# A change to a kernel

A Trainium2 kernel in Tile. Each change is traced through the code before it is run; then its result is given, and at the end why.

## The inputs

The reference program's inputs, by name, type and shape:

~~~text
x: float32 [625, 512]
src: int32 [20625]
dst: int32 [20625]
edge_type_4: int32 [20625]
edge_weight: float32 [20625]
L0_gnn_W_self: float32 [512, 512]
L0_gnn_b_self: float32 [512]
L0_gnn_W_rel: float32 [4, 512, 512]
L0_gnn_b_rel: float32 [4, 512]
L0_gnn_ln1_g: float32 [512]
L0_gnn_ln1_b: float32 [512]
L0_gnn_ln2_g: float32 [512]
L0_gnn_ln2_b: float32 [512]
L0_gnn_W_ffn1: float32 [512, 1024]
L0_gnn_b_ffn1: float32 [1024]
L0_gnn_W_ffn2: float32 [1024, 512]
L0_gnn_b_ffn2: float32 [512]
~~~

## The kernel

This version passes the check below. Parts that the changes do not touch are left out, as marked.

~~~python
from contextlib import ExitStack
import math
import concourse.bass as bass
import concourse.tile as tile
from concourse import mybir
from concourse.masks import make_identity
from concourse._compat import with_exitstack
F32 = mybir.dt.float32
F32R = mybir.dt.float32r
I32 = mybir.dt.int32
BF16 = mybir.dt.bfloat16
AF = mybir.ActivationFunctionType
ALU = mybir.AluOpType
P = 128
EG = 3
class EdgePlan:
    def __init__(self, n_nodes, n_tiles, n_free, nb):
# ... lines 18 to 21 left out
        self.window = []
        for j in range(n_tiles):
            lo = max((n for n in range(n_nodes) if edge_of(n, 1) <= j * P), default=0)
            hi = min((n for n in range(n_nodes) if edge_of(n, -1) > j * P + P - 1), default=n_nodes)
# ... lines 26 to 28 left out
        self.first = [b * P - (self.gap if b > 1 else 0) for b in range(nb)]
        self.size = [P - (self.gap if b == 1 else 0) for b in range(nb)]
        inner = [j for j in range(n_tiles) if set(self.blocks_of(j)) <= set(range(1, nb - 1))]
        self.group0, self.groups = inner[0], len(inner) // EG
        for j in range(self.group0, self.group0 + EG * self.groups, EG):
            self.window[j:j + EG] = [(self.window[j][0], self.window[j + EG - 1][1])] * EG
        self.s1, self.s8 = round(P / per_node), round(8 * P / per_node)
        starts = [self.s8 * (j // 8) + self.s1 * (j % 8) for j in range(n_tiles)]
        self.base = min(w[0] - s for w, s in zip(self.window, starts))
        self.width = max(w[1] - s for w, s in zip(self.window, starts)) - self.base
        self.starts = [s + self.base for s in starts]
        self.blocks = [self.blocks_of(j) for j in range(n_tiles)]
        self.window = [(self.row(lo), self.row(hi - 1) + 1) for lo, hi in self.window]
    def blocks_of(self, j):
        lo, hi = self.window[j]
        return list(range(self.row(lo) // P, self.row(hi - 1) // P + 1))
    def row(self, node):
        return node + (self.gap if node >= self.gap_at else 0)
class Plan:
# ... lines 48 to 50 left out
    def __init__(self, buffers):
        self.buffers, self.ops = dict(buffers), []
    def op(self, engine, us, fn, after=(), take=(), give=(), lag=0.08, rank=None, order=False):
        o = Plan.Op()
        o.engine, o.us, o.fn, o.take, o.give, o.lag, o.rank = engine, us, fn, list(take), list(give), lag, rank
        if engine == "PE":
            o.lag = max(lag, Plan.BEHIND)
        o.after = [(a, a.us if order and a.engine == engine else a.us + (0.0 if a.engine == engine == "PE" else a.lag))
                   for a in after if a is not None]
        o.n, o.at, o.nexts = len(self.ops), None, []
        for a, _ in o.after:
            a.nexts.append(o)
        self.ops.append(o)
        return o
    def emit(self):
        for o in reversed(self.ops):
            o.tail = o.us + o.lag + max((b.tail for b in o.nexts), default=0.0)
        order = self.times()
        for o in order:
            if o.fn:
                o.fn()
    def times(self):
        left, order, t = list(self.ops), [], 0.0
        free, buffers, back = {"POOL": 0.5}, dict(self.buffers), []
        key = lambda o: (o.rank if o.rank else (4, -o.tail), o.n)
        while left:
# ... lines 77 to 80 left out
            for o in left:
                if free.get(o.engine, 0.0) > t + 1e-6 or any(buffers[k] < o.take.count(k) for k in o.take):
                    continue
                if any(a.at is None or a.at + d > t + 1e-6 for a, d in o.after):
                    continue
                if o.engine not in can or key(o) < key(can[o.engine]):
                    can[o.engine] = o
            for o in can.values():
                if any(buffers[k] < o.take.count(k) for k in o.take):
                    continue
                o.at = t
                for k in o.take:
                    buffers[k] -= 1
                back += [(t + o.us + o.lag, k) for k in o.give]
                free[o.engine] = t + o.us
                left.remove(o)
                order.append(o)
            if not can:
                times = [e[0] for e in back] + list(free.values())
                times += [max(a.at + d for a, d in o.after) for o in left
                          if o.after and all(a.at is not None for a, _ in o.after)]
                t = min(x for x in times if x > t + 1e-6)
        return order
@with_exitstack
def gnn_layer(ctx, tc, x, edges, edge_groups, w_self, w_rel, w_ffn1, w_ffn2, rows_in, bf1_in, out, n_edges):
    nc = tc.nc
    N, D = out.shape
    R = w_rel.shape[0]
    F = w_ffn1.shape[1]
    NT = edges.shape[2]
    NB = -(-N // P)
    NP = NB * P
    KD = D // P
    KF = F // P
# ... lines 115 to 117 left out
    NC = R * NB
    HOTS = 4
    OUTER = (0, NB - 1)
    tiles_of = {b: [j for j in range(NT) if plan[j] == [b]] for b in OUTER}
    outer = [(b, tiles_of[b][0], len(tiles_of[b])) for b in OUTER]
    def window(b, j):
        return max(ep.window[j][0], b * P), min(ep.window[j][1], (b + 1) * P)
    PE, DVE, ACT = mybir.EngineType.PE, mybir.EngineType.DVE, mybir.EngineType.Activation
    const = ctx.enter_context(tc.tile_pool(name="const", bufs=1))
    work = ctx.enter_context(tc.tile_pool(name="work", bufs=2))
    dram = ctx.enter_context(tc.tile_pool(name="dram", bufs=1, space=bass.MemoryType.DRAM))
# ... lines 129 to 134 stand in the diff
    brel_bc = early.tile([P, R * D], F32, name="brel_bc")
    rows = const.tile([P, 6 * D], F32, name="rows")
    ed = const.tile([P, 4, NT], I32, name="ed")
    ws_sb = const.tile([P, KD, D], F32, name="ws_sb")
    bf1 = const.tile([P, KF], F32, name="bf1")
    w1_sb = const.tile([P, KD, F], F32, name="w1_sb")
    w2_sb = const.tile([P, KF, D], F32, name="w2_sb")
    def load_x(b0, b1):
        nc.sync.dma_start(xs[:, b0:b1, :], x[ep.first[b0]:ep.first[b0] + (b1 - b0) * P, :].rearrange("(b p) d -> p b d", p=P))
    def load_wr(r, ks=((0, KD),)):
        wr_sb.setdefault(r, None)
        if wr_sb[r] is None:
            wr_sb[r] = early.tile([P, KD, D], F32, tag="wr", name=f"wr_{r}", bufs=2)
        for k0, k1 in ks:
            nc.sync.dma_start(wr_sb[r][:, k0:k1, :],
                              w_rel[r, k0 * P:k1 * P, :].rearrange("(k p) n -> p k n", p=P))
    wr_sb = {}
    def load_rows(to, n0, n1):
        nc.sync.dma_start(to, bass.AP(tensor=rows_in.tensor, offset=rows_in.offset + n0,
                                      ap=[[0, P], [1, n1 - n0]]))
# ... lines 155 to 186 left out
    GROUP0, GROUPS = ep.group0, ep.groups
    INNER = NB - len(OUTER)
# ... lines 189 to 198 left out
    before = const.tile([P, P], F32, name="before")
# ... lines 200 to 224 left out
    def turn(in_, name, n=KD):
        p = ps.tile([P, KD, P], F32, tag="ps", name=f"tp_{name}")
# ... lines 227 to 229 left out
    def transposed(dest, in_, name):
        n = dest.shape[1]
        nc.scalar.copy(dest, turn(in_, name, n)[:, :n, :])
    z = const.tile([P, NB, D], F32, name="z")
    hT = [const.tile([P, KD, P], F32, tag="T", name=f"hT_{b}", bufs=NB) for b in range(NB)]
# ... lines 235 to 251 left out
    KEPT = 5
    kept = {}
    def table_rows(r, i, between=None):
        p = ps.tile([P, D], F32, tag="ps", name=f"pt_{r}_{i}")
        for k in range(KD):
            if k == KD // 2 and between:
                between()
            nc.tensor.matmul(p, hT[i][:, k, :], wr_sb[r][:, k, :],
                             start=(k == 0), stop=(k == KD - 1))
        c = r * NB + i
# ... lines 262 to 268 stand in the diff
        nc.sync.dma_start(table[row0:row0 + P, :], m)
    def self_part(i):
        p = []
        def half_of(k0):
            if k0 == 0:
                p.append(ps.tile([P, D], F32, tag="ps", name=f"pz_{i}"))
            for k in range(k0, k0 + KD // 2):
                nc.tensor.matmul(p[0], hT[i][:, k, :], ws_sb[:, k, :],
                                 start=(k == 0), stop=(k == KD - 1))
        def added():
            nc.vector.scalar_tensor_tensor(z[:, i, :], p[0], rx[:, i, 1:2], z[:, i, :],
                                           op0=ALU.mult, op1=ALU.add)
        return (lambda: half_of(0)), (lambda: half_of(KD // 2)), added
# ... lines 282 to 285 left out
    node_i = early.tile([P, 2, NT], I32, name="node_i")
    shift = early.tile([P, 2, NT], F32, name="shift")
    n_out = const.tile([1, 1], I32, name="n_out")
    lim = early.tile([P, 4, NT], F32, name="lim")
    limits = []
    for j in range(NT):
        b0, b1 = plan[j][0], plan[j][-1]
        limits.append(window(b0, j) if b0 == b1 and b0 in OUTER else (b0 * P, (b1 + 1) * P))
# ... lines 294 to 301 left out
    def count_outside():
# ... lines 303 to 308 left out
        def total():
            pcnt = ps.tile([P, D], F32, tag="ps", name="pcnt")
# ... lines 311 to 314 left out
    NE = sum(n for _, _, n in outer)
    GW = D // NC
    outer_tiles = [(b, j) for b, j0, n in outer for j in range(j0, j0 + n)]
    bank_of = []
    for b, j in outer_tiles:
        lo, hi = window(b, j)
        if not bank_of or bank_of[-1][0] != b or hi - bank_of[-1][1] > GW:
            bank_of.append([b, lo, hi])
# ... lines 323 to 334 stand in the diff
        nc.vector.tensor_scalar(shift, fl[:, 0:2, :], float(ep.gap_at), float(ep.gap), op0=ALU.is_ge, op1=ALU.mult)
        nc.vector.tensor_add(fl[:, 0:2, :], fl[:, 0:2, :], shift)
        nc.vector.tensor_copy(node_i, fl[:, 0:2, :])
        k = 0
        for b, j0, n in outer:
# ... lines 340 to 342 left out
            nc.vector.tensor_scalar(key[:, 2, to], lim[:, 0, at], float(b * P), None, op0=ALU.max)
            nc.vector.tensor_sub(key[:, 2, to], dst_f[:, at], key[:, 2, to])
            nc.vector.tensor_copy(w2[:, 0, to], wgt[:, at])
            nc.vector.tensor_sub(w2[:, 1, to], wgt[:, at], w2[:, 0, to].bitcast(F32))
            k += n
        nc.vector.tensor_copy(key[:, 0:2, :], ki)
        k = 0
        for _, j0, n in outer:
            to, at = slice(k, k + n), slice(j0, j0 + n)
            nc.vector.scalar_tensor_tensor(key[:, 1, to], typ_f[:, at], float(NB), key[:, 1, to],
                                           op0=ALU.mult, op1=ALU.add)
# ... lines 354 to 422 stand in the diff
    nc.gpsimd.iota(starts, pattern=[[ep.s8, -(-NT // 8)], [ep.s1, 8]], base=ep.base, channel_multiplier=0,
                   allow_small_or_imprecise_dtypes=True)
    dst_mod = const.tile([P, NT], F32, name="dst_mod")
    def degree_columns():
        nc.vector.tensor_sub(lim[:, 2, :], dst_f, starts.rearrange("p a b -> p (a b)")[:, :NT])
        nc.vector.tensor_sub(lim[:, 2, :], lim[:, 2, :], shift[:, 1, :])
        rel = early.tile([P, NT], BF16, name="rel")
# ... lines 430 to 444 left out
    def group_columns():
        first = grouped(dst_f)[:, :, 0:1].to_broadcast([P, GROUPS, EG - 1])
        nc.vector.scalar_tensor_tensor(wgt_g, grouped(dst_f)[:, :, 1:], 0.0, first, op0=ALU.add, op1=ALU.not_equal,
                                       accum_out=x_missing)
        nc.vector.tensor_tensor(wgt_g, grouped(dst_f)[:, :, 1:], first, op=ALU.is_equal)
# ... lines 450 to 454 left out
    def degree_hots(j0, nj, rel, row_w, w3):
        oc = early.tile([P, nj, W], BF16, tag="oc", name=f"oc_{j0}", bufs=len(chunks))
        nc.vector.tensor_tensor(oc, rel[:, j0:j0 + nj].unsqueeze(2).to_broadcast([P, nj, W]),
                                row_w.unsqueeze(1).to_broadcast([P, nj, W]), op=ALU.is_equal)
        return j0, nj, oc, w3
    pdeg = {}
    def degree_sums(j0, nj, oc, w3):
        for j in range(j0, j0 + nj):
            s = ep.starts[j]
            lo, hi = max(s, 0), min(s + W, NP)
            for q in range(lo // D, (hi - 1) // D + 1):
                a, z_ = max(lo, q * D), min(hi, (q + 1) * D)
                if q not in pdeg:
                    pool, tag = (ps_one, "one") if q == 0 else (ps, "ps")
                    pdeg[q] = pool.tile([P, D], F32, tag=tag, name=f"pdeg_{q}")
                    nc.tensor.matmul(pdeg[q][:4, :], zeros[:, :4], zeros, start=True, stop=False)
                last = j == NT - 1 or ep.starts[j + 1] >= (q + 1) * D
                nc.tensor.matmul(pdeg[q][:4, a - q * D:z_ - q * D], w3[:, j, :], oc[:, j - j0, a - s:z_ - s],
                                 start=False, stop=last)
    dg = const.tile([4, NP], F32, name="dg")
    counts = const.tile([P, NB - 1], F32, name="counts")
    def first_edges():
        first = ps.tile([P, D], F32, tag="ps", name="first_edges")
        nc.tensor.matmul(first[:, :INNER], before, counts[:, 1:], start=True, stop=False)
        for k in range(INNER):
            nc.tensor.matmul(first[:, k:INNER], all_ones, counts[:, :INNER - k], start=False, stop=(k == INNER - 1))
        near = 1.5 * 2.0 ** 23
        g = xw[:, 1, :]
        nc.vector.tensor_scalar(g, first[:, :INNER], -(GROUP0 * P + (EG - 1) / 2), 1.0 / EG, op0=ALU.add, op1=ALU.mult)
# ... lines 484 to 491 left out
    def first_columns():
# ... lines 493 to 498 left out
        nc.vector.tensor_tensor(x_on, x_cols[:, :, 1:, 1], of_node.unsqueeze(2).to_broadcast([P, INNER, EG - 1]),
                                op=ALU.is_equal)
        nc.vector.tensor_tensor(xw[:, 2, :], x_cols[:, :, 0, 1], of_node, op=ALU.not_equal)
        nc.vector.tensor_mul(x_on, x_on, xw[:, 2, :].unsqueeze(2).to_broadcast([P, INNER, EG - 1]))
# ... lines 503 to 505 left out
        nc.vector.tensor_mul(x_on, x_on, rdeg[:, 1:NB - 1].unsqueeze(2).to_broadcast([P, INNER, EG - 1]))
    def degree_end():
# ... lines 508 to 510 left out
        def spread_rows():
            pr = ps.tile([P, D], F32, tag="ps", name="pr")
            for b in range(NB):
                nc.tensor.transpose(pr[:, 4 * b:4 * b + 4], dg[:, ep.first[b]:ep.first[b] + P], ident[:4, :4])
            sums = pr[:, :4 * NB].rearrange("p (b k) -> p b k", k=4)
            nc.vector.memset(counts, 0.0)
            for b in range(NB - 2):
                n = ep.size[b]
                nc.vector.tensor_copy(counts[:n, b:b + 1], sums[:n, b, 3:4])
            nc.vector.tensor_copy(counts[:, NB - 2:NB - 1], sums[:, NB - 2, 3:4])
            nc.vector.reduce_sum(rdeg, sums[:, :, 0:3], axis=mybir.AxisListType.X)
            nc.vector.tensor_scalar(rdeg, rdeg, 1.0, None, op0=ALU.max)
            nc.vector.reciprocal(rdeg, rdeg)
        return spread_rows
    def rsqrt_steps(box, first):
# ... lines 526 to 536 left out
        return [("r0", "DVE", 0.36, guess, [first])] + [
            (f"r{i + 1}", "DVE", 0.40, lambda three=three: improve(three), [f"r{i}"])
            for i, three in enumerate((3.0, 12.0, 768.0))]
    def first_norm(zi, name, got, pool_pow=False):
# ... lines 541 to 545 left out
        def centred():
            got["a"] = edge.tile([P, D], F32, tag="ow", name=f"za_{name}", bufs=OW)
            nc.vector.scalar_tensor_tensor(got["a"], zi, got["mean"], g1_bc, op0=ALU.subtract, op1=ALU.mult)
        def scaled():
            got["x1"] = edge.tile([P, D], F32, tag="ow", name=f"x1_{name}", bufs=OW)
# ... lines 551 to 555 left out
        return [("st", "DVE", 0.68, stats_, []), ("mean", "DVE", 0.36, mean_, ["st"])] + rs + [
            ("a", "DVE", 0.70, centred, ["mean"]), ("x1", "DVE", 0.72, scaled, ["a", "r3"]),
            ("bias", "DVE", 0.66, bias, ["x1"])]
    def root_steps(box, first):
        def root():
            nc.scalar.activation(box["t"][:, 1:2], box["t"][:, 0:1], AF.Sqrt)
        def improve():
            v, y, a = (box["t"][:, j:j + 1] for j in range(3))
# ... lines 564 to 566 left out
        return [("root", "ACT", 0.25, root, [first]), ("r3", "DVE", 0.55, improve, ["root", "a"])]
    def feed_forward(x1T_b, box, members, name, halves=False):
# ... lines 569 to 571 left out
        def up(f):
            pu = pus[f] = ps.tile([P, D], F32, tag="ps", name=f"pu_{name}_{f}")
# ... lines 574 to 576 left out
        def act(f):
            nc.scalar.activation(box["gT"][:, f, :nn], pus[f][:, :nn], AF.Gelu, bias=bf1[:, f:f + 1])
        def down(i):
            at, zi, xi, store = members[i]
            n = at.stop - at.start
            cols = [slice(*c) for c in zip(cuts, cuts[1:])] if halves else [slice(0, D)]
            po, got = {}, {}
            def part(h, f0, f1):
                c = cols[h]
                w = c.stop - c.start
                if f0 == 0:
                    po[h] = ps.tile([P, D], F32, tag="ps", name=f"po_{name}_{i}_{h}")
                for f in range(f0, f1):
                    nc.tensor.matmul(po[h][:n, :w], box["gT"][:, f, at], w2_sb[:, f, c],
                                     start=(f == 0), stop=(f == KF - 1))
            def summed(h):
                c = cols[h]
                if h == 0:
                    got["y"] = edge.tile([P, D], F32, tag="ow", name=f"y_{name}_{i}", bufs=OW)
                    got["st"] = work.tile([P, 2, 6], F32, tag="bn", name=f"st_y{name}_{i}", bufs=HOTS)
# ... lines 597 to 601 left out
            def mean_():
                got["mean"], got["t"] = aggregate(got["st"][:, :len(cols), :], f"y{name}_{i}")
            def centred():
                got["a"] = edge.tile([P, D], F32, tag="ow", name=f"ya_{name}_{i}", bufs=OW)
# ... lines 606 to 613 left out
            parts = [(h, f, f + n_f, n_f * 0.87 * (cols[h].stop - cols[h].start) / D, lambda h=h, f=f: part(h, f, f + n_f))
                     for h in range(len(cols)) for f in range(0, KF, n_f)]
            norm = []
            for h in range(len(cols)):
                w = (cols[h].stop - cols[h].start) / D
                norm.append((f"y{h}", "DVE", 0.66 * w + (0.5 if n < P else 0.0), lambda h=h: summed(h),
                             [f"po{h}", "z"] + ([f"y{h - 1}"] if h else [])))
                norm.append((f"st{h}", "DVE", 0.70 * w, lambda h=h: stats_(h), [f"y{h}"]))
            norm.append(("mean", "DVE", 0.36, mean_, [f"st{h}" for h in range(len(cols))]))
            norm += [] if halves else rsqrt_steps(got, "mean")
            norm.append(("a", "DVE", 0.70, centred, ["mean"]))
            norm += root_steps(got, "mean") if halves else []
            norm.append(("scaled", "DVE", 0.72, scaled, ["a", "r3"]))
            norm.append(("stored", "SP", 0.0, None, ["scaled"]))
            return parts, norm
        return [(lambda f=f: up(f), lambda f=f: act(f)) for f in range(KF)], [down(i) for i in range(len(members))]
    def store_block(b, o, c):
        n, at = ep.size[b], ep.first[b]
        whole = n if n == P else n // 16 * 16
        nc.sync.dma_start(out[at:at + whole, c], o[:whole, c])
        if whole < n:
# ... lines 635 to 647 stand in the diff
    LA = 3
    CH = 2
# ... lines 650 to 657 stand in the diff
        stats = x_stats(0)
        def next_norm(i):
            nonlocal stats
            if i < NB:
                pre_norm(i, stats)
            if i + 1 < NB:
                stats = x_stats(i + 1)
        warm = ps_one.tile([P, D], F32, tag="one", name="warm")
        for _ in range(WARM):
            nc.tensor.matmul(warm, zeros[:, :P], zeros, start=True, stop=True)
        next_norm(0)
        hots, hots_1, hots_2, made = [], [], [], 0
# ... lines 670 to 673 left out
        for r in range(R):
            for i in range(NB):
                def next_transposed():
                    transposed(hT[i + 1], z[:, i + 1, :], f"h{i + 1}")
                    next_norm(i + 2)
                table_rows(r, i, next_transposed if r == 0 and i + 1 < NB else None)
                for made_ in hots_2:
                    outer_sums(*made_)
# ... lines 682 to 690 stand in the diff
                    edge_columns()
                    cols = degree_columns()
                    group_columns()
                if r == 3:
                    nc.vector.scalar_tensor_tensor(z[:, i, :], z[:, i, :], rx[:, i, 1:2], bself_bc,
# ... lines 696 to 700 left out
                if r >= 2 and i > 0 and made < len(chunks):
                    hots.append(degree_hots(*chunks[made], *cols))
# ... lines 703 to 706 left out
        for made_ in hots_2 + hots_1:
            outer_sums(*made_)
        for made_ in hots:
            degree_sums(*made_)
        spread_rows = degree_end()
    early_stack.close()
    edge = ctx.enter_context(tc.tile_pool(name="edge", bufs=3))
    of_sum = {}
    for j in range(NT):
        if len(plan[j]) > 1 or plan[j][0] not in OUTER:
# ... lines 717 to 735 stand in the diff
        s = op("PE", 1.735, second, after=[s], give=["T"], lag=0.25, rank=rank)
        own[b] = op("DVE", 0.68, added, after=[s], give=["ps"], rank=(0.6,) if b in OUTER else None)
    acc = {}
    adds = {b: [] for b in range(NB)}
    def gather(j, ms):
        ms[j] = edge.tile([P, D], F32, tag="ms", name=f"ms_{j}", bufs=MS)
        nc.gpsimd.indirect_dma_start(
            out=ms[j], out_offset=None, in_=table[:, :],
            in_offset=bass.IndirectOffsetOnAxis(ap=row_i[:, j:j + 1], axis=0))
    def first_row(j, ms, box):
        box["sum"] = edge.tile([P, D], F32, tag="es", name=f"es_{j}", bufs=ES)
        nc.vector.tensor_scalar(box["sum"], ms[j], wgt[:, j:j + 1], None, op0=ALU.mult)
    def row_added(j, ms, box):
        k, q = divmod(j - GROUP0, EG)
        nc.vector.scalar_tensor_tensor(box["sum"], ms[j], wgt_g[:, k, q - 1:q], box["sum"], op0=ALU.mult, op1=ALU.add)
    def edge_hots(bs, units, ohs):
        ng, j = len(units), units[0][0]
        ohs[0] = edge.tile([P, G, P], F32, tag="oh", name=f"oh_{j}", bufs=OHS)
# ... lines 754 to 758 left out
        nc.vector.tensor_tensor(
            ohs[0][:, :ng, :], d.unsqueeze(2).to_broadcast([P, ng, P]),
            row.unsqueeze(1).to_broadcast([P, ng, P]), op=ALU.is_equal)
    def edge_sum(bs, k, q, last, ohs, box):
        if k == 0:
            acc[bs] = ps_acc.tile([P, D], F32, tag="acc", name=f"acc{bs[0]}_{len(bs)}")
        nc.tensor.matmul(acc[bs], ohs[0][:, q, :], box["sum"], start=(k == 0), stop=last)
    def add_first(b, q, ms):
        nc.vector.scalar_tensor_tensor(z[:, b, :], ms[-b, q], x_on[:, b - 1, q:q + 1], z[:, b, :], op0=ALU.mult, op1=ALU.add)
    def gather_first(b, q, ms):
        ms[-b, q] = edge.tile([P, D], F32, tag="ms", name=f"ms_first{b}_{q}", bufs=MS)
        nc.gpsimd.indirect_dma_start(
            out=ms[-b, q], out_offset=None, in_=table[:, :],
            in_offset=bass.IndirectOffsetOnAxis(ap=x_row[:, b - 1, q:q + 1], axis=0))
    def add_to(b, of, rows_):
        nc.vector.scalar_tensor_tensor(z[rows_, b, :], of()[rows_, :], rdeg[rows_, b:b + 1], z[rows_, b, :],
                                       op0=ALU.mult, op1=ALU.add)
# ... lines 776 to 782 stand in the diff
        for j in tiles:
            if GROUP0 <= j < GROUP0 + EG * GROUPS and (j - GROUP0) % EG:
                units[-1].append(j)
            else:
                units.append([j])
        m, k0 = None, 0
        for b in range(1, NB - 1):
            if bs == ((b, b + 1) if b < NB - 2 else (b,)):
                for q in range(EG - 1):
                    g_last = op("POOL", GATHER, lambda b=b, q=q: gather_first(b, q, ms), after=[g_last, first_ready],
                                take=["ms"], lag=LAND, order=True, rank=(0, n))
                    adds[b].append(op("DVE", 0.75, lambda b=b, q=q: add_first(b, q, ms), after=[g_last, spread],
                                      give=["ms"], lag=SLACK, rank=(0.3, n)))
        for k, unit in enumerate(units):
            box, needs, got = {}, [], []
            rank = (0, n)
            if k == k0 or (k - k0) % G == 0 or len(unit) != len(units[k - 1]):
                k0 = k
                some = [u for u in units[k:k + G] if len(u) == len(unit)]
                ohs = [None]
                hots_op = op("DVE", 0.17 * len(some) + 0.03, lambda bs=bs, some=some, ohs=ohs: edge_hots(bs, some, ohs),
                             after=[g_before], take=["oh"], rank=(0.5, n))
# ... lines 805 to 811 stand in the diff
                got.append(g_last)
                n += 1
            h = None
            for q, (j, g) in enumerate(zip(unit, got)):
                if q == 0:
                    h = op("DVE", 0.43, lambda j=j, box=box: first_row(j, ms, box), after=[g], take=["es"], give=["ms"],
                           lag=SLACK, rank=rank)
                else:
                    h = op("DVE", 0.75, lambda j=j, box=box: row_added(j, ms, box), after=[g, h], give=["ms"],
                           lag=SLACK, rank=rank)
            end = unit is units[-1]
            m = op("PE", 0.87, lambda bs=bs, k=k, q=k - k0, end=end, ohs=ohs, box=box: edge_sum(bs, k, q, end, ohs, box),
                   after=[h, hots_op, m], take=["acc"] if k == 0 else [],
                   give=["es"] + (["oh"] if unit is some[-1] else []), lag=0.25, rank=rank)
        for q, b in enumerate(bs):
            half_ = slice(0, P) if len(bs) == 1 else slice(H, P) if q == 0 else slice(0, H)
# ... lines 828 to 859 stand in the diff
    sums_done = {}
    x1T = {}
    def copy_turned(p, b):
        x1T[b] = const.tile([P, KD, P], F32, tag="T", name=f"x1T_{b}", bufs=NB)
        nc.scalar.copy(x1T[b], p[0])
    for b in range(NB):
        got, dep = {}, adds[b]
        steps = first_norm(z[:, b, :], b, got, pool_pow=(b == inner[-1]))
        made = {}
        for name, eng, us, fn, needs in steps:
            made[name] = op(eng, us, fn, after=[made[a] for a in needs] if needs else dep + [own[b]],
                            lag=1.0 if name == "x1" and b != inner[-1] else 0.08, take=["ow"] * (2 if name in ("a", "x1") else 0),
                            give=["ow"] * {"x1": 2, "bias": 1}.get(name, 0),
                            rank=(0.4,) if b in OUTER and name != "bias" else None)
        p = [None]
        t = op("PE", 0.46, lambda got=got, p=p, b=b: p.__setitem__(0, turn(got["x1"], f"x1_{b}")),
               after=[made["x1"]], take=["ps"], give=["ow"], rank=(1,))
        turned[b] = op("ACT", 0.62, lambda p=p, b=b: copy_turned(p, b), after=[t], take=["T"], give=["ps"], rank=None)
# ... lines 878 to 880 left out
    for blocks in together:
        members, n = [], 0
        last = blocks == together[-1]
        for b in blocks:
            nb_ = ep.size[b]
            members.append((slice(n, n + nb_), z[:, b, :], xs[:, b, :], lambda o, c, b=b: store_block(b, o, c)))
            n += nb_
        box = {}
        def new_gT(box=box, name=blocks[0]):
            box["gT"] = edge.tile([P, KF, P], F32, tag="gT", name=f"gT_{name}", bufs=GT)
        ups, downs = feed_forward(lambda b=blocks[0]: x1T[b], box, members, blocks[0], halves=last)
        gel = []
        for f, (up, act) in enumerate(ups):
            d_last = op("PE", 1.66 if len(blocks) > 1 else 0.89,
                        (lambda up=up, new_gT=new_gT: (new_gT(), up())) if f == 0 else up,
                        after=[turned[b] for b in blocks] + [d_last], take=["ps"] + (["gT"] * 2 if f == 0 else []),
                        give=["T"] if f == KF - 1 else [], rank=None)
            gel.append(op("ACT", 0.46 if len(blocks) > 1 else 0.37, act, after=[d_last], give=["ps"], rank=None))
        if last:
            turned_g2 = [op("DVE", 0.4, lambda: nc.vector.tensor_scalar(g2_bc, g2_bc, -RS / 2, None, op0=ALU.mult),
                            after=turned_g2),
                         op("ACT", 1.5, lambda: nc.scalar.activation(root_of, ones, AF.Sqrt), after=gel)]
        for i, (parts, norm) in enumerate(downs):
            made, d = {}, d_last
            behind = down_last
            for h, f0, f1, us, fn in parts:
                d = op("PE", us, fn, after=gel[f0:f1] + [d, behind], take=["ps"] if f0 == 0 else [],
                       give=["gT"] * (2 // len(downs)) if f1 == KF and h == parts[-1][0] else [], rank=None)
                made[f"po{h}"] = down_last = d
            made["z"] = sums_done[blocks[i]]
            for name, eng, us, fn, needs in norm:
                made[name] = op(eng, us, fn, after=[made[a] for a in needs] + (turned_g2 if last and name == "mean" else []),
                                take=["ow"] * (2 if name in ("y0", "a") else 0),
                                give=["ps"] if name[0] == "y" else ["ow"] * 4 if name == "stored" else [], rank=None)
            if not last:
                turned_g2.append(made["a"])
    with tc.manual_schedule(engines={PE, DVE, ACT, mybir.EngineType.Pool, mybir.EngineType.SP}):
        todo.emit()
    with tc.If(at_["outside"] > 0):
# ... lines 920 to 924 left out
        with tc.For_i(0, NT, 1) as j:
# ... lines 926 to 930 left out
            gm = edge.tile([P, D], F32, tag="ow", name="gm", bufs=OW)
# ... lines 932 to 934 left out
            go = edge.tile([P, NP], F32, tag="gT", name="go", bufs=GT)
            nc.vector.tensor_scalar(go, node_row, gw[:, 0:1], gw[:, 1:2],
                                    op0=ALU.is_equal, op1=ALU.mult)
            pd = ps.tile([P, D], F32, tag="ps", name="pd")
            for b in range(NB):
                pg = ps_one.tile([P, D], F32, tag="one", name=f"pg{b}")
# ... lines 941 to 946 left out
        with tc.For_i(0, NB, 1) as b:
            xb = edge.tile([P, D], F32, tag="ms", name="xb", bufs=MS)
# ... lines 949 to 953 left out
            zb = edge.tile([P, D], F32, tag="ms", name="zb", bufs=MS)
            nc.vector.tensor_scalar(zb, xb, mean, 0.0, op0=ALU.subtract, op1=ALU.max)
            nc.vector.tensor_add(xb, xb, b2_bc)
            hT_ = const.tile([P, KD, P], F32, tag="T", name="hT_again", bufs=NB)
            transposed(hT_, zb, "h_again")
            pz = ps.tile([P, D], F32, tag="ps", name="pz_again")
# ... lines 960 to 965 left out
            ext = edge.tile([P, D], F32, tag="ms", name="ext", bufs=MS)
# ... lines 967 to 969 left out
            for _, _, _, step, _ in first_norm(zb, "again", got):
                step()
            x1T_ = const.tile([P, KD, P], F32, tag="T", name="x1T_again", bufs=NB)
            transposed(x1T_, got["x1"], "x1_again")
            box = {"gT": edge.tile([P, KF, P], F32, tag="gT", name="gT_again", bufs=GT)}
            ups, downs = feed_forward(
                lambda: x1T_, box,
# ... lines 977 to 980 left out
            for parts, norm in downs:
                for *_, step in parts:
                    step()
                for _, _, _, step, _ in norm:
                    if step:
                        step()
_WS = ["L0_gnn_W_self", "L0_gnn_W_rel", "L0_gnn_W_ffn1", "L0_gnn_W_ffn2"]
_ROWS = ["L0_gnn_b_rel", "L0_gnn_b_self", "L0_gnn_ln1_g", "L0_gnn_ln1_b", "L0_gnn_ln2_g",
         "L0_gnn_ln2_b", "L0_gnn_b_ffn2"]
_OUTS = [((625, 512), "float32")]
def kernel(**inputs):
# ... lines 992 to 998 stand in the diff
    nt = -(-n_edges // P)
    def tiled(v, fill):
        v = _np.concatenate([v, _np.full(nt * P - n_edges, fill, v.dtype)])
        v = v.reshape(nt, P).copy()
        at = slice(ep.group0, ep.group0 + EG * ep.groups)
        v[at] = v[at].reshape(ep.groups, P, EG).transpose(0, 2, 1).reshape(EG * ep.groups, P)
        return v.T
# ... lines 1006 to 1010 left out
    fields = fields[ep.group0 * P:(ep.group0 + EG * ep.groups) * P].reshape(ep.groups * P, 4 * EG)
# ... lines 1012 to 1017 left out
    bf1 = _np.ascontiguousarray(a["L0_gnn_b_ffn1"].reshape(-1, P).T)
    arrays, args = {}, []
    for name, v in [("x", x), ("edges", edges), ("edge_groups", edge_groups), *((k, a[k]) for k in _WS), ("rows", rows), ("bf1", bf1)]:
        arrays[f"in_{name}_dram"] = v
        args.append(nc.dram_tensor(f"in_{name}_dram", v.shape, mybir.dt.from_np(v.dtype), kind="ExternalInput").ap())
    for i, (shape, dtype) in enumerate(_OUTS):
        dt = mybir.dt.from_np(_np.dtype(dtype))
        args.append(nc.dram_tensor(f"out_{i}_dram", shape, dt, kind="ExternalOutput").ap())
# ... lines 1026 to 1029 left out
~~~

## The check

Each version is built for the chip and then run in the instruction-level simulator with its race detector on. The run must end, and the outputs must be finite and agree with the reference within bounds. A version can fail by a data race, a semaphore race, a deadlock, NaN or inf, wrong values, a read of memory that it has not written, or a refusal by the build. The simulator fills memory that was never written with NaN and refuses most reads of bytes that still belong to an earlier tile. Tile gives a tile its slot at its first write; tiles of one tag take their slots in the order in which the code first writes them, while other ready work may be reordered; a deadlock over slots is found when the kernel is built.

## Change 1, to the kernel above

~~~diff
--- before.py
+++ after.py
@@ -129,6 +129,7 @@
     ps = ctx.enter_context(tc.tile_pool(name="ps", bufs=4, space=bass.MemoryType.PSUM))
     ps_acc = ctx.enter_context(tc.tile_pool(name="ps_acc", bufs=2, space=bass.MemoryType.PSUM))
     ps_one = ctx.enter_context(tc.tile_pool(name="ps_one", bufs=2, space=bass.MemoryType.PSUM))
+    mid = ctx.enter_context(tc.tile_pool(name="mid", bufs=1))
     early_stack = ctx.enter_context(ExitStack())
     early = early_stack.enter_context(tc.tile_pool(name="early", bufs=1))
     xs = const.tile([P, NB, D], F32, name="xs")
@@ -262,7 +263,7 @@
         if c >= NC - KEPT:
             m = kept[c] = const.tile([P, D], F32, name=f"m_{c}")
         else:
-            m = early.tile([P, D], F32, tag="msg", name=f"m_{c}", bufs=2)
+            m = early.tile([P, D], F32, tag="msg", name=f"m_{c}", bufs=3)
         nc.vector.scalar_tensor_tensor(m, p, rx[:, i, 1:2], brel_bc[:, r * D:(r + 1) * D],
                                        op0=ALU.mult, op1=ALU.add)
         row0 = r * NP + i * P
@@ -323,12 +324,12 @@
         else:
             bank_of.append(bank_of[-1])
             bank_of[-1][2] = hi
-    key = early.tile([P, 3, NE], F32, name="key")
+    key = mid.tile([P, 3, NE], F32, name="key")
     sums_w = {}
-    key_row = early.tile([P, GW * NC], F32, name="key_row")
+    key_row = mid.tile([P, GW * NC], F32, name="key_row")
     nc.gpsimd.iota(key_row, pattern=[[1, GW * NC]], base=0, channel_multiplier=0,
                    allow_small_or_imprecise_dtypes=True)
-    w2 = early.tile([P, 2, NE], F32R, name="w2")
+    w2 = mid.tile([P, 2, NE], F32R, name="w2")
     def outer_columns():
         ki = key[:, 0:2, :].bitcast(I32)
         nc.vector.tensor_copy(fl, ed[:, 0:3, :])
@@ -354,69 +355,83 @@
             k += n
         nc.vector.scalar_tensor_tensor(key[:, 1, :], key[:, 2, :], float(NC), key[:, 1, :],
                                        op0=ALU.mult, op1=ALU.add)
-    bank = []
+    bank = {}
     def empty_bank(k):
         b, n0, n1 = bank_of[k]
-        p, t = bank[-1], early.tile([P, D], F32, tag="sum", name=f"sum_{b}_{n0}", bufs=3)
-        if b not in sums_w:
+        p, t = bank[b, n0], mid.tile([P, D], F32, tag="sum", name=f"sum_{b}_{n0}", bufs=SUM)
+        starts_ = b not in sums_w
+        if starts_:
             sums_w[b] = const.tile([P, NC, P], F32, name=f"sums_w{b}")
-            for a, e in ((0, n0 - b * P), (max(bk[2] for bk in bank_of if bk[0] == b) - b * P, P)):
-                for a_ in range(a, e, GW):
-                    n = min(GW, e - a_)
-                    nc.scalar.activation(sums_w[b][:, :, a_:a_ + n], key_row[:, :NC * n].rearrange(
-                        "p (c n) -> p c n", c=NC), AF.Copy, scale=0.0)
             both = n0
         else:
             m0, both, t_ = sums[-1]
-            nc.vector.tensor_add(t[:, :(both - n0) * NC], p[:, :(both - n0) * NC],
-                                 t_[:, (n0 - m0) * NC:(both - m0) * NC])
         sums.append((n0, n1, t))
-        if n1 > both:
-            nc.scalar.copy(t[:, (both - n0) * NC:(n1 - n0) * NC], p[:, (both - n0) * NC:(n1 - n0) * NC])
         end = bank_of[k + 1][1] if k + 1 < NE and bank_of[k + 1][0] == b else n1
-        nc.scalar.copy(sums_w[b][:, :, n0 - b * P:end - b * P].rearrange("p c n -> p n c"),
-                       t[:, :(end - n0) * NC].rearrange("p (n c) -> p n c", c=NC))
+        def added():
+            if not starts_:
+                nc.vector.tensor_add(t[:, :(both - n0) * NC], p[:, :(both - n0) * NC],
+                                     t_[:, (n0 - m0) * NC:(both - m0) * NC])
+        def copied():
+            if starts_:
+                for a, e in ((0, n0 - b * P), (max(bk[2] for bk in bank_of if bk[0] == b) - b * P, P)):
+                    for a_ in range(a, e, GW):
+                        n = min(GW, e - a_)
+                        nc.scalar.activation(sums_w[b][:, :, a_:a_ + n], key_row[:, :NC * n].rearrange(
+                            "p (c n) -> p c n", c=NC), AF.Copy, scale=0.0)
+            if n1 > both:
+                nc.scalar.copy(t[:, (both - n0) * NC:(n1 - n0) * NC], p[:, (both - n0) * NC:(n1 - n0) * NC])
+            nc.scalar.copy(sums_w[b][:, :, n0 - b * P:end - b * P].rearrange("p c n -> p n c"),
+                           t[:, :(end - n0) * NC].rearrange("p (n c) -> p n c", c=NC))
+        return added, copied
     sums = []
     def first_of_bank(k):
         return k == 0 or bank_of[k - 1] is not bank_of[k]
     OD_W = max(window(b, j)[1] - window(b, j)[0] for k, (b, j) in enumerate(outer_tiles) if not first_of_bank(k))
-    def outer_hots(k0, n):
-        oh = early.tile([P, 2, P], F32, tag="os", name=f"os_{k0}", bufs=2)
-        ohw = early.tile([P, 2, 2, P], F32R, tag="ohw", name=f"ohw_{k0}", bufs=OH)
-        nc.vector.tensor_tensor(oh[:, :n, :], key[:, 0, k0:k0 + n].unsqueeze(2).to_broadcast([P, n, P]),
+    def node_hots(k0, n, box):
+        box["oh"] = mid.tile([P, 2, P], F32, tag="os", name=f"os_{k0}", bufs=2)
+        nc.vector.tensor_tensor(box["oh"][:, :n, :], key[:, 0, k0:k0 + n].unsqueeze(2).to_broadcast([P, n, P]),
                                 node_row[:, :P].unsqueeze(1).to_broadcast([P, n, P]), op=ALU.is_equal)
-        ows = []
         for k in range(k0, k0 + n):
             b, j = outer_tiles[k]
             lo, hi = window(b, j)
             if first_of_bank(k):
                 hi = bank_of[k][2]
-            for part in range(2):
-                nc.scalar.activation(ohw[:, k - k0, part, :], oh[:, k - k0, :], AF.Copy,
-                                     scale=w2[:, part, k:k + 1].bitcast(F32))
-            if first_of_bank(k):
-                ow = early.tile([P, GW * NC], F32R, tag="od1", name=f"od_{k}", bufs=3)
+                ow = mid.tile([P, GW * NC], F32R, tag="od1", name=f"od_{k}", bufs=OD1)
             else:
-                ow = early.tile([P, OD_W * NC], F32R, tag="od", name=f"od_{k}", bufs=OD)
+                ow = mid.tile([P, OD_W * NC], F32R, tag="od", name=f"od_{k}", bufs=OD)
             nc.vector.tensor_scalar(ow[:, :(hi - lo) * NC], key_row[:, :(hi - lo) * NC], key[:, 1, k:k + 1],
                                     None, op0=ALU.is_equal)
-            ows.append(ow)
-        return k0, n, ohw, ows
-    def outer_sums(k0, n, ohw, ows):
-        for k, ow in zip(range(k0, k0 + n), ows):
-            _, n0, n1 = bank_of[k]
-            lo, hi = window(*outer_tiles[k])
-            last = k + 1 == NE or first_of_bank(k + 1)
-            if first_of_bank(k):
-                pool, tag = (ps_one, "one") if len(bank) % 3 == 2 else (ps_acc, "acc")
-                bank.append(pool.tile([P, D], F32, tag=tag, name=f"bank_{k}"))
+            box[k] = ow
+    def weighted_hots(k0, n, box):
+        box["ohw"] = mid.tile([P, 2, 2, P], F32R, tag="ohw", name=f"ohw_{k0}", bufs=OH)
+        for k in range(k0, k0 + n):
             for part in range(2):
-                start = part == 0 and first_of_bank(k)
-                end = n1 if start else hi
-                nc.tensor.matmul(bank[-1][:, (lo - n0) * NC:(end - n0) * NC], ohw[:, k - k0, part, :],
-                                 ow[:, :(end - lo) * NC], start=start, stop=(last and part == 1))
-            if last:
-                empty_bank(k)
+                nc.scalar.activation(box["ohw"][:, k - k0, part, :], box["oh"][:, k - k0, :], AF.Copy,
+                                     scale=w2[:, part, k:k + 1].bitcast(F32))
+    def last_of_bank(k):
+        return k + 1 == NE or first_of_bank(k + 1)
+    def outer_sum(k, k0, box, place):
+        b, n0, n1 = bank_of[k]
+        lo, hi = window(*outer_tiles[k])
+        if first_of_bank(k):
+            pool, tag = place()
+            bank[b, n0] = pool.tile([P, D], F32, tag=tag, name=f"bank_{k}")
+        for part in range(2):
+            start = part == 0 and first_of_bank(k)
+            end = n1 if start else hi
+            nc.tensor.matmul(bank[b, n0][:, (lo - n0) * NC:(end - n0) * NC], box["ohw"][:, k - k0, part, :],
+                             box[k][:, :(end - lo) * NC], start=start, stop=(last_of_bank(k) and part == 1))
+    def outer_hots(k0, n):
+        box = {}
+        node_hots(k0, n, box)
+        weighted_hots(k0, n, box)
+        return k0, n, box
+    def outer_sums(k0, n, box):
+        for k in range(k0, k0 + n):
+            outer_sum(k, k0, box, lambda: (ps_one, "one") if len(bank) % 3 == 2 else (ps_acc, "acc"))
+            if last_of_bank(k):
+                for step in empty_bank(k):
+                    step()
     rdeg = const.tile([P, NB], F32, name="rdeg")
     W = ep.width
     starts = early.tile([P, -(-NT // 8), 8], F32, name="starts")
@@ -635,13 +650,15 @@
             nc.scalar.dma_start(out[at + whole:at + n, c], o[whole:n, c])
     DG = 27
     MS = 6
-    OD = 5
-    OH = 4
+    OD = 4
+    OD1 = 2
+    OH = 3
+    SUM = 3
     WARM = 8
-    ES = 12
+    ES = 8
     LAND = 3.0
-    OHS = 5
-    OW = 6
+    OHS = 3
+    OW = 5
     GT = 2
     GATHER = 1.3
     SLACK = 1.2
@@ -650,8 +667,9 @@
     chunks = [(j0, min(DG, NT - j0)) for j0 in range(0, NT, DG)]
     groups, k = [], 0
     for _, _, n in outer:
-        groups += [(k + a, min(2, n - a)) for a in range(0, n, 2)]
+        groups.append([(k + a, min(2, n - a)) for a in range(0, n, 2)])
         k += n
+    groups, later_groups = groups
     with tc.manual_schedule(engines={PE, DVE, ACT, mybir.EngineType.Pool}):
         nc.scalar.activation(gelu_of, ones, AF.Gelu)
         group_constants()
@@ -682,9 +700,8 @@
                 hots_2, hots_1 = hots_1, []
                 if (r, i) == (0, 2):
                     outer_columns()
-                for _ in range(2):
-                    if (r, i) >= (0, 3) and groups:
-                        hots_1.append(outer_hots(*groups.pop(0)))
+                if (r, i) >= (0, 3) and groups:
+                    hots_1.append(outer_hots(*groups.pop(0)))
                 if (r, i) == (0, NB - 1):
                     set_limits(1)
                 if (r, i) == (2, 0):
@@ -717,19 +734,19 @@
             of_sum.setdefault(tuple(plan[j]), []).append(j)
     order_of = sorted(of_sum, key=lambda bs: (not set(bs) & set(OUTER), -bs[0] if set(bs) & set(OUTER) else bs))
     inner = [b for b in range(NB) if b not in OUTER]
-    together = [[OUTER[1]], [OUTER[0]]] + [[b] for b in inner]
+    together = [[OUTER[0]], [OUTER[1]]] + [[b] for b in inner]
     G = 4
-    todo = Plan(dict(ms=MS, es=ES, oh=OHS, tr=LA, ps=4, acc=2, one=2, ow=2 * OW, gT=2 * GT, T=0))
+    todo = Plan(dict(ms=MS, es=ES, oh=OHS, tr=LA, ps=4, acc=2, one=2, ow=2 * OW, gT=2 * GT, T=0, os=2, ohw=OH, od=OD, od1=OD1))
     op = todo.op
     at_ = {}
-    turned_down = op("PE", 0.4, lambda: at_.update(spread=spread_rows()), rank=(2, 0.5), take=["ps"])
-    spread = op("DVE", 1.2, None, after=[turned_down], give=["ps"], rank=(0.6,))
-    first_at = op("PE", 0.6, first_edges, after=[spread], take=["ps"], rank=(2, 0.6))
-    first_at = op("DVE", 0.6, None, after=[first_at], give=["ps"], rank=(0.6,))
+    turned_down = op("PE", 0.4, lambda: at_.update(spread=spread_rows()), rank=(0.01,), take=["ps"])
+    spread = op("DVE", 1.2, None, after=[turned_down], give=["ps"], rank=(0.01,))
+    first_at = op("PE", 0.6, first_edges, after=[spread], take=["ps"], rank=(0.01,))
+    first_at = op("DVE", 0.6, None, after=[first_at], give=["ps"], rank=(0.01,))
     def read_outside():
         at_["outside"] = nc.values_load(n_out[0:1, 0:1], min_val=0, max_val=4 * P * NT)
     own = {}
-    for n, b in enumerate((OUTER[1], OUTER[0], *inner)):
+    for n, b in enumerate((OUTER[0], OUTER[1], *inner)):
         first, second, added = self_part(b)
         rank = (2, 0.1 * n) if n < len(OUTER) else (5, n)
         s = op("PE", 1.735, first, take=["ps"], rank=rank)
@@ -776,7 +793,7 @@
     H = P // 2
     ms = {}
     g_last, g_before, n, first_ready = None, None, 0, None
-    AT_FIRST = 12
+    AT_FIRST = 8
     for bs in order_of:
         tiles = of_sum[bs]
         units = []
@@ -805,7 +822,7 @@
             for j in unit:
                 if n == AT_FIRST:
                     g_last = op("POOL", 3.6, load_first_edges, after=[g_last, first_at], lag=3.0, order=True, rank=rank)
-                    first_ready = op("DVE", 2.4, first_columns, after=[g_last], rank=(0.55,))
+                    first_ready = op("DVE", 2.4, first_columns, after=[g_last], rank=(0.2,))
                 g_before = g_last
                 g_last = op("POOL", GATHER, lambda j=j: gather(j, ms), after=[g_last], take=["ms"], lag=LAND, order=True,
                             rank=rank)
@@ -828,32 +845,51 @@
             m = op("DVE", 0.72, lambda b=b, bs=bs, half_=half_: add_to(b, lambda: acc[bs], half_),
                    after=[m, spread], give=["acc"] if b == bs[-1] else [], rank=(0.3, n))
             adds[b].append(m)
-    def chunk_load(c, n):
-        t = edge.tile([P, CH, D], F32, tag="tr", name=f"tr_{c}", bufs=LA)
-        kept.update({c + k: t[:, k, :] for k in range(n)})
+    def chunk_load(b, c, n):
+        t = edge.tile([P, CH, D], F32, tag="tr", name=f"tr_{b}_{c}", bufs=LA)
+        kept.update({(b, c + k): t[:, k, :] for k in range(n)})
         nc.sync.dma_start(t[:, :n, :], table[c * P:(c + n) * P, :].rearrange("(k p) d -> p k d", p=P))
     def chunk_sum(b, c, first, last):
         if first:
             acc[b,] = ps_one.tile([P, D], F32, tag="one", name=f"acc{b}")
-        nc.tensor.matmul(acc[b,], sums_w[b][:, c, :], kept[c], start=first, stop=last)
+        nc.tensor.matmul(acc[b,], sums_w[b][:, c, :], kept[(b, c) if (b, c) in kept else c], start=first, stop=last)
+    banked, before_, held = [], None, {}
+    for i, (k0, n_) in enumerate(later_groups):
+        box = {}
+        rank = (0.55, i)
+        big = sum(first_of_bank(k) for k in range(k0, k0 + n_))
+        h = op("DVE", 0.1 + 0.15 * n_ + 0.40 * n_, lambda k0=k0, n_=n_, box=box: node_hots(k0, n_, box),
+               take=["os"] + ["od1"] * big + ["od"] * (n_ - big), rank=rank)
+        h = op("ACT", 0.78 * n_, lambda k0=k0, n_=n_, box=box: weighted_hots(k0, n_, box), after=[h], take=["ohw"],
+               give=["os"], rank=(3, i))
+        for k in range(k0, k0 + n_):
+            first, last = first_of_bank(k), last_of_bank(k)
+            before_ = op("PE", 0.34, lambda k=k, k0=k0, box=box: outer_sum(k, k0, box, lambda: (ps, "ps")),
+                         after=[h, before_], take=["ps"] if first else [],
+                         give=["od1" if first else "od"] + (["ohw"] if k == k0 + n_ - 1 else []), lag=0.25, rank=(2, 1 + 0.01 * i))
+            if last:
+                steps = {}
+                e = op("DVE", 0.38, lambda k=k, steps=steps: (steps.update(zip("ac", empty_bank(k))), steps["a"]()),
+                       after=[before_, *banked[-1:]], rank=(0.5, i))
+                banked.append(op("ACT", 1.05, lambda steps=steps: steps["c"](), after=[e], give=["ps"], rank=(2, i)))
     m, ld, t, here = {b: None for b in OUTER}, None, None, {}
     stay = list(range(NC - KEPT, NC))
-    for i, (b, c) in enumerate([(OUTER[1], c) for c in stay] + [(b, c) for c in range(NC - KEPT) for b in OUTER[::-1]]
-                               + [(OUTER[0], c) for c in stay]):
-        if c not in here and c not in stay:
+    for i, (b, c) in enumerate([(OUTER[0], c) for c in (*stay, *range(NC - KEPT))]
+                               + [(OUTER[1], c) for c in (*range(NC - KEPT), *stay)]):
+        if (b, c) not in here and c not in stay:
             n = min(CH, NC - KEPT - c)
-            ld = op("SP", 0.3, lambda c=c, n=n: chunk_load(c, n), after=[ld], take=["tr"], lag=6.2, order=True,
+            ld = op("SP", 0.3, lambda b=b, c=c, n=n: chunk_load(b, c, n), after=[ld], take=["tr"], lag=6.2, order=True,
                     rank=(0, i))
-            here.update({c + k: ld for k in range(n)})
-        first, last = m[b] is None, c == (NC - KEPT - 1 if b == OUTER[1] else NC - 1)
+            here.update({(b, c + k): ld for k in range(n)})
+        first, last = m[b] is None, c == (NC - KEPT - 1 if b == OUTER[0] else NC - 1)
         m[b] = op("PE", 0.87, lambda b=b, c=c, first=first, last=last: chunk_sum(b, c, first, last),
-                  after=[m[b], here.get(c)], take=["one"] if first else [],
-                  give=["tr"] if b == OUTER[0] and c in here and (c % CH == CH - 1 or c == NC - KEPT - 1) else [], lag=0.25, rank=(2, 2 + 0.01 * i))
+                  after=[m[b], here.get((b, c)), *(banked if b == OUTER[1] else [])], take=["one"] if first else [],
+                  give=["tr"] if (b, c) in here and (c % CH == CH - 1 or c == NC - KEPT - 1) else [], lag=0.25, rank=(2, 2 + 0.01 * i))
         if i == 8:
             t = op("PE", 0.1, lambda: total_outside(), after=[m[b], first_ready], take=["ps"], give=["ps"], lag=2.0, rank=(2, 2.085))
         if i == 16:
             op("PE", 0.1, read_outside, after=[t, m[b]], rank=(2, 2.165))
-    for b in (OUTER[1], OUTER[0]):
+    for b in OUTER:
         adds[b].append(op("DVE", 0.72, lambda b=b: add_to(b, lambda: acc[b,], slice(0, P)),
                           after=[m[b], spread], give=["one"], rank=(0.4,)))
     turned = {}
@@ -992,7 +1028,7 @@
     import numpy as _np
     import concourse.bacc as _bacc
     from concourse.bass_utils import run_bass_kernel_spmd as _run
-    nc = _bacc.Bacc("TRN2", target_bir_lowering=False, num_devices=1)
+    nc = _bacc.Bacc("TRN2", target_bir_lowering=False, num_devices=1, dynamic_dma_scratch_size=4096)
     a = {k: _np.ascontiguousarray(v) for k, v in inputs.items()}
     n_nodes = a["x"].shape[0]
     n_edges = a["src"].shape[0]
~~~

### Trace

1. Hunks in order.
 - Pool `mid` (bufs=1) opens before `early_stack`.
 - Tag `msg` goes from 2 to 3 buffers.
 - `key`, `key_row`, `w2` and tags `sum`, `os`, `ohw`, `od1`, `od` move from `early` to `mid`.
 - `bank` becomes a dict keyed `(b, n0)`. `empty_bank` returns `added, copied`. `outer_hots` and `outer_sums` are split into per-step functions.
 - OD 5→4, od1 3→2, OH 4→3, ES 12→8, OHS 5→3, OW 6→5; SUM=3 is new.
 - `groups` is split per outer block; the early loop makes one group per trip.
 - The second outer block's sums become Plan ops with PSUM tag `ps` and new counters `os`, `ohw`, `od`, `od1`.
 - Ranks of `turned_down`, `spread`, `first_at`, `first_ready` change; AT_FIRST 12→8.
 - Chunk loads are keyed `(b, c)` and done once per outer block; OUTER order is reversed.
 - `dynamic_dma_scratch_size=4096`.

2. Is everything the later ops read still alive once `early_stack.close()` has run? `node_hots` reads `key[:, 0, ...]`, `key_row` and `key[:, 1, k:k+1]`; `weighted_hots` reads `w2`. All are in `mid`, written by `outer_columns()` at `(0, 2)` and by the iota, over all NE columns. `node_row` is also read in the `For_i` over NT, after the close, so it cannot belong to `early`. `sums_w[b]` and `rdeg` are `const`. No read reaches a freed pool.

3. `empty_bank`, run by hand.
 - First bank of block b: `starts_` is true, `both = n0`, `added` does nothing, and `copied` fills the outside columns, then all of t (n1 > both), then `sums_w`.
 - Second bank: `m0, both, t_ = sums[-1]` unpacks (n0, n1, t) of the previous bank; `added` writes columns up to `both`, `copied` the rest.
 - First bank of OUTER[1]: `sums[-1]` belongs to OUTER[0], but `b not in sums_w` sends it to the first branch, so it is not mixed in. `t_` and `m0` stay unbound there and no closure uses them.
 - Three `sum` slots cover t and t_, and the e ops chain through `*banked[-1:]`. Every part of t that is read has been written.

4. Is the dict key unique, and is the early bank placement unchanged? Within a block, after its first tile, a new bank opens only when `hi - bank_of[-1][1] > GW`. A tile with the same lo would be wider than GW itself, which no bank could hold. `place()` is called before the assignment, so `len(bank) % 3` counts earlier banks as `len(bank)` did before.

5. Early slots, one group per trip. On trip t, `outer_sums` for group g-2 is emitted, then the hots of group g; alive are g-1 and g, four tiles. `ohw` needs 2 of 3 and `od` at most 4 of 4. `od1` needs the firsts among four tiles: with banks of two or more tiles (F n F n, F n n F) that is 2 of 2. Could three firsts fall in four tiles and block the DVE? Then the DVE write of the third waits on PE sums of g-1, whose operands were issued earlier on DVE and ACT. What stands before those sums on PE is the next `table_rows`, which draws on `ps` slots emptied by earlier DVE work; some neighbouring lines are left out. One-tile banks would be needed; the old 3 `od1` slots for eight live tiles suggest banks of about three. No cycle is shown.

6. Group supply: OUTER[0] alone, one group per trip from (0, 3). R is at least 4, so at least 17 trips remain. The tile count is hidden. The tail loop `hots_2 + hots_1` sums whatever is in flight, and `sums_w[0]` is then complete before the edge phase.

7. The Plan ops for OUTER[1]. A group takes `os`, plus `od1` for each first and `od` for each other tile; each sum gives its own back; `ohw` is given at the group's last tile; `os` by `weighted_hots`. The counts balance. Could the Plan jam, with a later group overtaking a blocked one? A group short of `od1` may be overtaken by groups with no first, each taking 2 `od`. A jam needs two such overtakers holding all 4, while `od1` is exhausted by earlier firsts that PE frees in turn and one of whose groups still holds an `od` of its own. That contradicts itself for ordinary bank lengths. Emission follows Plan order, so real slots are reused only after their readers have been emitted.

8. PSUM `ps`: a bank takes one at its first matmul and the ACT copy gives it back. Completing the bank needs later hots and the `before_` chain, none of which takes another `ps`. With four `ps` tiles and self parts, turns and ups each releasing without another, no circle appears. Each bank is its own tile, and the first `start=True` matmul covers the bank to n1 (`end = n1 if start`), so later parts add onto set bits. The Trainium skill's PSUM page says a second opener in the same bank and quadrant would clear the first's bits; separate tiles avoid that.

9. Chunk sums. OUTER[0] order is stay, then 0..NC-KEPT-1; last is NC-KEPT-1, correct. OUTER[1] is the reverse; last is NC-1, correct. `kept[(b, c)]` is set by `chunk_load`, which the PE op follows through `here.get((b, c))`; stay chunks fall back to `kept[c]`. `tr` is given at odd c or at the last loaded chunk, once per load. OUTER[1] waits on all of `banked`, so `sums_w[4]` exists by then. OUTER[1] loads may hold all 3 `tr`, but the `ld` chain puts OUTER[0]'s loads first. i = 8 and 16 fall inside OUTER[0] when NC is 20 or more.

10. Smaller pools. ES=8 and OHS=3: units take `es` and `oh` in gather order and release through the ordered m chain, so the earliest always advances. OW=5 gives 10 halves; five blocks all holding `a` and wanting `x1` would jam (12 halves would not), but the blocks finish staggered, and `x1` follows `a` in about a microsecond. AT_FIRST=8 brings `first_ready` forward; `load_first_edges` waits for `first_at`, which now has rank 0.01 and needs only `spread`.

11. Space. The edge phase gains `sum` 6 KiB, `os` 2, `ohw` 6, `od1` up to 4, `key_row` about 2, `key` and `w2` (5 × NE × 4 bytes), and `od` (4 × OD_W × NC × 4 bytes, unknown); it loses ES 8 KiB, OHS 4, OW 2 and 12 of scratch. Roughly balanced; the total cannot be formed. The smaller scratch holds fewer software descriptors; the skill names overflow as a hang cause, but a gather here is 128 rows of 2 KiB spread over 16 engines, so few per ring.

12. Weighing: values, keys, flags and waits trace cleanly. The riskiest new access is the PE read of `sums_w[OUTER[1]]` in the edge phase, closed by `*(banked if b == OUTER[1] else [])`. Left over are unseen space and a slot jam at build. The forecast is a pass.

Verdict before the run: it passes the check (chance of passing: 75 in 100).

### Result

The version passed the check.

## Why change 1 passed

A near version read memory that it had not written, or went out of bounds:

~~~text
RuntimeError: Attempt to read data for sbuf tensor sum_4_520_1314 (id: 226) accessed memory that's potentially conflicting with
  - sum_0_31_640 (line 361, id: 117)
  - sum_0_68_764 (line 361, id: 145)
  - sum_0_98_879 (line 361, id: 169)
~~~

From that version to this one (the hunks that bear on the fault; 2 others are left out):

~~~diff
--- before.py
+++ after.py
@@ -871,19 +871,19 @@
                 steps = {}
                 e = op("DVE", 0.38, lambda k=k, steps=steps: (steps.update(zip("ac", empty_bank(k))), steps["a"]()),
-                       after=[before_], rank=(0.5, i))
+                       after=[before_, *banked[-1:]], rank=(0.5, i))
                 banked.append(op("ACT", 1.05, lambda steps=steps: steps["c"](), after=[e], give=["ps"], rank=(2, i)))
     m, ld, t, here = {b: None for b in OUTER}, None, None, {}
     stay = list(range(NC - KEPT, NC))
-    for i, (b, c) in enumerate([(OUTER[0], c) for c in stay] + [(b, c) for c in range(NC - KEPT) for b in OUTER]
-                               + [(OUTER[1], c) for c in stay]):
-        if c not in here and c not in stay:
+    for i, (b, c) in enumerate([(OUTER[0], c) for c in (*stay, *range(NC - KEPT))]
+                               + [(OUTER[1], c) for c in (*range(NC - KEPT), *stay)]):
+        if (b, c) not in here and c not in stay:
             n = min(CH, NC - KEPT - c)
-            ld = op("SP", 0.3, lambda c=c, n=n: chunk_load(c, n), after=[ld], take=["tr"], lag=6.2, order=True,
+            ld = op("SP", 0.3, lambda b=b, c=c, n=n: chunk_load(b, c, n), after=[ld], take=["tr"], lag=6.2, order=True,
                     rank=(0, i))
-            here.update({c + k: ld for k in range(n)})
+            here.update({(b, c + k): ld for k in range(n)})
         first, last = m[b] is None, c == (NC - KEPT - 1 if b == OUTER[0] else NC - 1)
         m[b] = op("PE", 0.87, lambda b=b, c=c, first=first, last=last: chunk_sum(b, c, first, last),
-                  after=[m[b], here.get(c), *(banked if b == OUTER[1] else [])], take=["one"] if first else [],
-                  give=["tr"] if b == OUTER[1] and c in here and (c % CH == CH - 1 or c == NC - KEPT - 1) else [], lag=0.25, rank=(2, 2 + 0.01 * i))
+                  after=[m[b], here.get((b, c)), *(banked if b == OUTER[1] else [])], take=["one"] if first else [],
+                  give=["tr"] if (b, c) in here and (c % CH == CH - 1 or c == NC - KEPT - 1) else [], lag=0.25, rank=(2, 2 + 0.01 * i))
         if i == 8:
             t = op("PE", 0.1, lambda: total_outside(), after=[m[b], first_ready], take=["ps"], give=["ps"], lag=2.0, rank=(2, 2.085))
~~~

The fragile spot is `added` for the second and later banks of OUTER[1]. It reads `t_[:, (n0 - m0) * NC:(both - m0) * NC]`, part of the previous bank's `sum` tile, on DVE. For a block's first bank `added` does nothing, so ACT's `copied` writes all of that tile's columns from `n0` to `n1`; for later banks ACT writes the columns past `both`. `emit` calls functions in Plan order, so the ACT op must come before the next bank's DVE op.

The near version gave that op only `after=[before_]`, the matmul chain, with rank `(0.5, i)` against `(2, i)` for the copy on another engine. Nothing held `added` behind the preceding `copied`. Its message fits: `sum_4_520` is read while the bytes still conflict with three earlier `sum_0` tiles. Likely `sum_4_520`, an OUTER[1] bank's tile, had not yet been written by its `copied`; the message does not name the reading instruction.

Here `after=[before_, *banked[-1:]]` puts the last bank's ACT copy first. `banked` is read as each op is made, so its last entry is exactly the preceding bank. The deciding rule, that the part of a tile which an op such as this `tensor_add` reads must be written in emitted order before it is read, comes from the code and the message.

The trace in hindsight. The forecast was right. Step 3 decided it: "the e ops chain through `*banked[-1:]`. Every part of t that is read has been written." That is the dependency whose absence broke the near version. Step 12 ranked the `sums_w[OUTER[1]]` read as riskiest, but the near version already had `*(banked if b == OUTER[1] else [])` and failed on a `sum` tile instead.

Steps 5, 6, 7, 10 and 11 rested partly on unprinted bank lengths, tile counts, `OD_W` or left-out lines. The pass settles, for the simulator and the build, their doubts about `od1` slots, the `ow` halves, space and the smaller scratch; what the smaller scratch does on a chip is not run.

To carry over. When a helper that ran its steps in order is split into separately scheduled ops on different engines, list each tile one bank's step reads from the previous bank, and check that the op's `after` names the op that writes it, not only the matmul chain.
